# Weight preparation, first-norm statistics and weight save/reload traffic rescheduled across the phases of a macaron FFN–attention–FFN kernel

A Trainium2 kernel in raw Bass, reviewed for correctness before it was run.

## The reference

~~~python
import numpy as np
import jax
import jax.numpy as jnp
def _softmax(x, axis=-1):
    return jax.nn.softmax(x, axis=axis)
def _gelu(x):
    return jax.nn.gelu(x, approximate=True)
def _silu(x):
    return jax.nn.silu(x)
def _sigmoid(x):
    return jax.nn.sigmoid(x)
def _layernorm(x, axis=-1, eps=1e-05):
    m = jnp.mean(x, axis=axis, keepdims=True)
    v = jnp.var(x, axis=axis, keepdims=True)
    return (x - m) / jnp.sqrt(v + eps)
def _scatter_add(tgt, idx, src, axis=0):
    return tgt.at[idx].add(src)
def _segment_sum(src, seg, n):
    return jax.ops.segment_sum(src, seg, n)
kernel_name = 'mk_macaron_d1_jaxref_r4_230e6f'
def setup_inputs(seed: int=0):
    np.random.seed(seed)
    _w = jnp.asarray
    def _L0_attn_setup():
        import jax, jax.numpy as jnp
        import numpy as np
        B, S, D, H = (2, 256, 256, 16)
        DK = D // H
        DE = D // 8
        SCALE = 1.0 / float(np.sqrt(DK))
        def _reference_tuple_inner(X, Wq, Wk, Wv, Wo, We):
            b, s, d = X.shape
            h, dk = (H, d // H)
            ctx = X @ We.T
            influence = jnp.einsum('bqe,bke->bqk', ctx, ctx)
            def heads(W):
                return (X @ W.T).reshape(b, s, h, dk).transpose(0, 2, 1, 3)
            Q, K, V = (heads(Wq), heads(Wk), heads(Wv))
            scores = jnp.einsum('bhqd,bhkd->bhqk', Q, K) * SCALE + 0.1 * influence[:, None]
            attn = jax.nn.softmax(scores, axis=-1)
            out = jnp.einsum('bhqk,bhkd->bhqd', attn, V)
            out = out.transpose(0, 2, 1, 3).reshape(b, s, d) @ Wo.T
            return (out, attn)
        key = jax.random.key(seed)
        ks = jax.random.split(key, 6)
        p = lambda k, shape: jax.random.normal(k, shape, dtype=jnp.float32) * 0.02
        return {'X': jax.random.normal(ks[0], (B, S, D), dtype=jnp.float32), 'Wq': p(ks[1], (D, D)), 'Wk': p(ks[2], (D, D)), 'Wv': p(ks[3], (D, D)), 'Wo': p(ks[4], (D, D)), 'We': p(ks[5], (DE, D))}
    _L0_attn_in = _L0_attn_setup()
    def _L0_ffn_setup():
        import jax, jax.numpy as jnp
        import numpy as np
        BLOCK = 16
        _GRID = jnp.array([0.0, 0.5, 1.0, 1.5, 2.0, 3.0, 4.0, 6.0], dtype=jnp.float32)
        _MID = jnp.array([0.25, 0.75, 1.25, 1.75, 2.5, 3.5, 5.0], dtype=jnp.float32)
        def fp4_quant_dequant(x):
            shape = x.shape
            xb = x.reshape(shape[:-1] + (shape[-1] // BLOCK, BLOCK))
            scale = jnp.max(jnp.abs(xb), axis=-1, keepdims=True) / 6.0
            scale = jnp.maximum(scale, jnp.float32(1e-12))
            xn = xb / scale
            idx = jnp.searchsorted(_MID, jnp.abs(xn))
            q = _GRID[idx] * jnp.sign(xn) * scale
            return q.reshape(shape)
        def fp4_linear(x, w):
            xq = fp4_quant_dequant(x)
            wq = fp4_quant_dequant(w)
            return jnp.einsum('bsk,nk->bsn', xq, wq)
        key = jax.random.key(seed)
        k1, k2, k3, k4 = jax.random.split(key, 4)
        H, I = (256, 704)
        x = jax.random.normal(k1, (4, 1024, H), dtype=jnp.float32)
        w_gate = jax.random.normal(k2, (I, H), dtype=jnp.float32) * 0.02
        w_up = jax.random.normal(k3, (I, H), dtype=jnp.float32) * 0.02
        w_down = jax.random.normal(k4, (H, I), dtype=jnp.float32) * 0.02
        return {'x': x, 'w_gate': w_gate, 'w_up': w_up, 'w_down': w_down}
    _L0_ffn_in = _L0_ffn_setup()
    _d = {'L0_attn_X': _L0_attn_in['X'], 'L0_attn_Wq': _L0_attn_in['Wq'], 'L0_attn_Wk': _L0_attn_in['Wk'], 'L0_attn_Wv': _L0_attn_in['Wv'], 'L0_attn_Wo': _L0_attn_in['Wo'], 'L0_attn_We': _L0_attn_in['We'], 'L0_ffn_w_gate': _L0_ffn_in['w_gate'], 'L0_ffn_w_up': _L0_ffn_in['w_up'], 'L0_ffn_w_down': _L0_ffn_in['w_down']}
    _x0 = _d['L0_attn_X']
    _d['L0_attn_X'] = jax.random.normal(jax.random.fold_in(jax.random.key(seed), 1), (1, 4096, 256), dtype=_x0.dtype)
    del _x0
    return _d
def reference(L0_attn_X, L0_attn_Wq, L0_attn_Wk, L0_attn_Wv, L0_attn_Wo, L0_attn_We, L0_ffn_w_gate, L0_ffn_w_up, L0_ffn_w_down):
    def _L0_attn_ref(X, Wq, Wk, Wv, Wo, We):
        import jax, jax.numpy as jnp
        import numpy as np
        B, S, D, H = (2, 256, 256, 16)
        DK = D // H
        DE = D // 8
        SCALE = 1.0 / float(np.sqrt(DK))
        def _reference_tuple_inner(X, Wq, Wk, Wv, Wo, We):
            b, s, d = X.shape
            h, dk = (H, d // H)
            ctx = X @ We.T
            influence = jnp.einsum('bqe,bke->bqk', ctx, ctx)
            def heads(W):
                return (X @ W.T).reshape(b, s, h, dk).transpose(0, 2, 1, 3)
            Q, K, V = (heads(Wq), heads(Wk), heads(Wv))
            scores = jnp.einsum('bhqd,bhkd->bhqk', Q, K) * SCALE + 0.1 * influence[:, None]
            attn = jax.nn.softmax(scores, axis=-1)
            out = jnp.einsum('bhqk,bhkd->bhqd', attn, V)
            out = out.transpose(0, 2, 1, 3).reshape(b, s, d) @ Wo.T
            return (out, attn)
        return _reference_tuple_inner(X, Wq, Wk, Wv, Wo, We)[0]
    def _L0_ffn_ref(x, w_gate, w_up, w_down):
        import jax, jax.numpy as jnp
        import numpy as np
        BLOCK = 16
        _GRID = jnp.array([0.0, 0.5, 1.0, 1.5, 2.0, 3.0, 4.0, 6.0], dtype=jnp.float32)
        _MID = jnp.array([0.25, 0.75, 1.25, 1.75, 2.5, 3.5, 5.0], dtype=jnp.float32)
        def fp4_quant_dequant(x):
            shape = x.shape
            xb = x.reshape(shape[:-1] + (shape[-1] // BLOCK, BLOCK))
            scale = jnp.max(jnp.abs(xb), axis=-1, keepdims=True) / 6.0
            scale = jnp.maximum(scale, jnp.float32(1e-12))
            xn = xb / scale
            idx = jnp.searchsorted(_MID, jnp.abs(xn))
            q = _GRID[idx] * jnp.sign(xn) * scale
            return q.reshape(shape)
        def fp4_linear(x, w):
            xq = fp4_quant_dequant(x)
            wq = fp4_quant_dequant(w)
            return jnp.einsum('bsk,nk->bsn', xq, wq)
        gate = fp4_linear(x, w_gate)
        y = fp4_linear(x, w_up)
        h = jax.nn.silu(gate) * y
        return fp4_linear(h, w_down)
    x = L0_attn_X
    x = x + 0.5 * _L0_ffn_ref(_layernorm(x, axis=-1), L0_ffn_w_gate, L0_ffn_w_up, L0_ffn_w_down)
    x = x + _L0_attn_ref(_layernorm(x, axis=-1), L0_attn_Wq, L0_attn_Wk, L0_attn_Wv, L0_attn_Wo, L0_attn_We)
    x = x + 0.5 * _L0_ffn_ref(_layernorm(x, axis=-1), L0_ffn_w_gate, L0_ffn_w_up, L0_ffn_w_down)
    return x
_drawn_inputs = setup_inputs
def setup_inputs(seed=0):
    import zlib
    import numpy as np
    out = dict(_drawn_inputs(seed))
    spreads = {}
    factors = {'L0_attn_Wq': 8.0,
     'L0_attn_Wk': 8.0,
     'L0_attn_Wv': 8.0,
     'L0_attn_Wo': 8.0,
     'L0_attn_We': 8.0}
    for name, (base, spread) in spreads.items():
        noise = np.random.default_rng([zlib.crc32(name.encode()), seed]).standard_normal(out[name].shape)
        drawn = base * np.exp(spread * noise) if base else spread * noise
        out[name] = jnp.asarray(drawn.astype(out[name].dtype))
    for name, factor in factors.items():
        out[name] = (out[name] * factor).astype(out[name].dtype)
    return out
~~~

## The kernel before

This version passed the check below.

Parts that the change does not touch are left out, as marked.

~~~python
from contextlib import ExitStack, contextmanager
import numpy as np
import concourse.bass as bass
from concourse import mybir
F32 = mybir.dt.float32
F32R = mybir.dt.float32r
I32 = mybir.dt.int32
ALU = mybir.AluOpType
ACT = mybir.ActivationFunctionType
AX = mybir.AxisListType
P = 128
T = 4096
TT = T // P
D = 256
KD = D // P
H = 16
DK = D // H
DE = D // 8
I = 704
HI = I // 2
IP = 768
KI = IP // P
BLK = 16
QB = 512
NQB = T // QB
KT = T // P
QT = QB // P
KB = T // 512
STEPS = H * NQB
EPS = 1e-5
SCALE = DK ** -0.5
ABOVE = 1.0 - 2.0 ** -22
class Chain:
    def __init__(self, eng, sem):
        self.eng, self.sem, self.base, self.n = eng, sem, 0, 0
    def step(self, ins):
        self.n += 1
        ins.then_inc(self.sem, 1)
# ... lines 39 to 59 left out
def blocks_of(ap):
    return ap.rearrange("p (b i) -> p b i", i=BLK)
def spread(ap, nb):
    return ap.unsqueeze(2).to_broadcast([ap.shape[0], nb, BLK])
class Quant:
    def __init__(self, src, nb, small, xn, step):
        self.src, self.nb, self.xn, self.step = src, nb, xn, step
        self.amax, self.scale, self.inv = small[:, 0, :], small[:, 1, :], small[:, 2, :]
QUANT_STEPS = 6
def quant_front(dve, quants):
    for q, chain in quants:
        chain.settle()
# ... lines 72 to 81 left out
    for q, chain in quants:
        chain.settle()
        chain.step(dve.tensor_tensor(blocks_of(q.xn), blocks_of(q.src), spread(q.inv, q.nb), ALU.mult))
    for q, chain in quants:
        chain.settle()
        chain.step(dve.tensor_scalar(q.step.bitcast(I32), q.xn.bitcast(I32), 0x7F800000, None, ALU.bitwise_and))
    last = []
    for q, chain in quants:
        chain.settle()
        last.append(dve.tensor_scalar(q.step, q.step, 1.0, 1.5 * 2.0 ** 22, ALU.max, ALU.mult))
    return last
def quant_back(pool, chain, q, dst, free=None):
    chain(pool.tensor_tensor(q.xn, q.xn, q.step, ALU.add))
    chain(pool.tensor_tensor(q.xn, q.xn, q.step, ALU.subtract))
    if free is not None:
        pool.wait_ge(*free)
    return pool.tensor_tensor(blocks_of(dst), blocks_of(q.xn), spread(q.scale, q.nb), ALU.mult)
def three_products(pe, out, w_hi, w_lo, m_hi, m_lo, start, stop):
    pe.matmul(out, w_hi, m_hi, start=start, stop=False)
    pe.matmul(out, w_hi, m_lo, start=False, stop=False)
    return pe.matmul(out, w_lo, m_hi, start=False, stop=stop)
def weights_phase(nc, sem, weights, ident, sel, x_all, x_in, out_w, dram):
    wg, wu, wd, wq, wk, wv, wo, we = weights
    with ExitStack() as ctx:
        sb = lambda name, shape, dt=F32: ctx.enter_context(nc.sbuf_tensor(name, shape, dt))
        RP = 88
        RT = I // RP
        raw = [sb("raw_gate", [RP, RT * D]), sb("raw_up", [RP, RT * D]), sb("raw_down", [P, KD * IP])]
        xn = [sb(f"w_xn{n}", [P, RT * D]) for n in range(2)]
        step = [sb(f"w_step{n}", [P, RT * D]) for n in range(2)]
        raw_attn = [sb(f"raw_attn{n}", [P, KD, D]) for n in range(4)]
        raw_e = sb("raw_e", [DE, D])
        nbm = RT * D // BLK
        small = [sb(f"w_small{n}", [P, 3, nbm]) for n in range(2)]
        quants = []
        for m in range(3):
            rows, nb = raw[m].shape[0], raw[m].shape[1] // BLK
            quants.append(Quant(raw[m][:, :], nb, small[m % 2][0:rows, :, 0:nb], xn[m % 2][0:rows, 0:nb * BLK], step[m % 2][0:rows, 0:nb * BLK]))
        ps = [ctx.enter_context(nc.psum_tensor(f"w_ps{n}", [P, 2, 512], F32)) for n in range(4)]
        x_loaded, w_loaded, pad_ready = sem("x_loaded"), [sem(f"w_loaded{n}") for n in range(8)], sem("pad_ready")
        ident_ready, w_chain, w_front, w_back = sem("ident_ready"), sem("w_chain"), sem("w_front"), sem("w_back")
        w_turned, w_hi_ready, w_lo_ready, w_saved = sem("w_turned"), sem("w_hi_ready"), sem("w_lo_ready"), sem("w_saved")
        w_pool = sem("w_pool")
        units = []
        for m, (hi, lo, at) in enumerate([(out_w["gu_hi"], out_w["gu_lo"], 0), (out_w["gu_hi"], out_w["gu_lo"], I)]):
            for k in range(KD):
                turns = [(raw[m][:, t * D + k * P:t * D + (k + 1) * P], RP, t // 4, (t % 4) * RP) for t in range(RT)]
                cols = slice(at, at + I)
                units.append((("ffn", m), turns, lambda q: q[:, 0:2, 0:HI],
                              hi[:, k, cols].rearrange("p (a b) -> p a b", a=2), lo[:, k, cols].rearrange("p (a b) -> p a b", a=2)))
        for k in range(0, KI, 4):
            n = min(4, KI - k)
            turns = [(raw[2][:, r * IP + (k + j) * P:r * IP + (k + j + 1) * P], P, j // 2, (j % 2) * D + r * P)
                     for j in range(n) for r in range(KD)]
            units.append((("ffn", 2), turns, lambda q, n=n: q[:, 0:n // 2, :],
                          out_w["d_hi"][:, k:k + n, :].rearrange("p (a b) c -> p a (b c)", b=2),
                          out_w["d_lo"][:, k:k + n, :].rearrange("p (a b) c -> p a (b c)", b=2)))
        for m, name in enumerate(["q", "k", "v", "o"]):
            turns = [(raw_attn[m][:, r, k * P:(k + 1) * P], P, 0, k * D + r * P) for k in range(KD) for r in range(KD)]
            units.append((("attn", 3 + m), turns, lambda q: q[:, 0, :],
                          out_w[name + "_hi"].rearrange("p a b -> p (a b)"), out_w[name + "_lo"].rearrange("p a b -> p (a b)")))
        turns = [(raw_e[:, k * P:(k + 1) * P], DE, 0, k * DE) for k in range(KD)]
        units.append((("attn", 7), turns, lambda q: q[:, 0, 0:KD * DE].rearrange("p (a b) -> p a b", a=KD),
                      out_w["e_hi"][:, :, 0:DE], out_w["e_lo"][:, :, 0:DE]))
        with nc.Block() as block:
            @block.sync
            def _(sp):
                sp.dma_start(raw[0][:, :].rearrange("p (t d) -> p t d", d=D), wg.rearrange("(t p) d -> p t d", p=RP)).then_inc(w_loaded[0], 16)
                sp.dma_start(raw[1][:, :].rearrange("p (t d) -> p t d", d=D), wu.rearrange("(t p) d -> p t d", p=RP)).then_inc(w_loaded[1], 16)
                sp.dma_start(raw[2][:, :].rearrange("p (r i) -> p r i", r=KD)[:, :, 0:I], wd.rearrange("(r p) i -> p r i", p=P)).then_inc(w_loaded[2], 16)
                for m, w in enumerate([wq, wk, wv, wo]):
                    sp.dma_start(raw_attn[m][:, :, :], w.rearrange("(r p) d -> p r d", p=P)).then_inc(w_loaded[3 + m], 16)
                sp.dma_start(raw_e[:, :], we).then_inc(w_loaded[7], 16)
                xv = x_in.rearrange("a (t p) d -> p (a t) d", p=P)
                for c in range(4):
                    sp.dma_start(x_all[:, c * 8:(c + 1) * 8, :], xv[:, c * 8:(c + 1) * 8, :]).then_inc(x_loaded, 16)
                sp.wait_ge(w_hi_ready, len(units))
                sp.wait_ge(w_lo_ready, len(units))
                for name in dram:
                    sp.dma_start(dram[name], out_w[name][:, :, :].bitcast(F32)).then_inc(w_saved, 16)
                sp.wait_ge(w_saved, 16 * len(dram))
                sp.wait_ge(x_loaded, 64)
            @block.gpsimd
            def _(pool):
                pool.memset(raw[2][:, :].rearrange("p (r i) -> p r i", r=KD)[:, :, I:IP], 0.0).then_inc(pad_ready, 1)
                for name in ("e_hi", "e_lo"):
                    pool.memset(out_w[name][:, :, DE:P].bitcast(F32), 0.0).then_inc(pad_ready, 1)
                pool.memset(ident[:, :], 0.0).then_inc(ident_ready, 1)
                pool.memset(sel[:, :], 0.0).then_inc(ident_ready, 1)
                pool.wait_ge(ident_ready, 2)
                pool.affine_select(out=ident[:, :], in_=ident[:, :], compare_op=ALU.not_equal, fill=1.0,
                                   base=0, pattern=[[-1, P]], channel_multiplier=1).then_inc(ident_ready, 1)
                for j in range(4):
                    pool.affine_select(out=sel[:, :], in_=sel[:, :], compare_op=ALU.not_equal, fill=1.0,
                                       base=-32 * j, pattern=[[-1, 32]], channel_multiplier=1).then_inc(ident_ready, 1)
                    pool.wait_ge(ident_ready, 4 + j)
                chain = Chain(pool, w_pool)
                for m in range(3):
                    pool.wait_ge(w_front, m + 1)
                    quant_back(pool, chain, quants[m], raw[m][:, :]).then_inc(w_back, 1)
            @block.vector
            def _(dve):
                chain = Chain(dve, w_chain)
                for m in range(3):
                    dve.wait_ge(w_loaded[m], 16)
                    if m == 2:
                        dve.wait_ge(pad_ready, 1)
                        dve.wait_ge(w_back, 1)
                    quant_front(dve, [(quants[m], chain)])[0].then_inc(w_front, 1)
                for u, (_, _, view, hi, lo) in enumerate(units):
                    dve.wait_ge(w_hi_ready, u + 1)
                    dve.tensor_tensor(lo, view(ps[u % 4]), hi.bitcast(F32), ALU.subtract).then_inc(w_lo_ready, 1)
            @block.tensor
            def _(pe):
                pe.wait_ge(ident_ready, 3)
                for u, ((kind, m), turns, *_) in enumerate(units):
                    if kind == "ffn":
                        pe.wait_ge(w_back, m + 1)
                    else:
                        pe.wait_ge(w_loaded[m], 16)
                    if u >= 4:
                        pe.wait_ge(w_lo_ready, u - 3)
                    for src, rows, bank, col in turns:
                        last = pe.transpose(ps[u % 4][:, bank, col:col + rows], src, ident[0:rows, 0:rows])
                    last.then_inc(w_turned, 1)
            @block.scalar
            def _(act):
                for u, (_, _, view, hi, lo) in enumerate(units):
                    act.wait_ge(w_turned, u + 1)
                    act.activation(hi, view(ps[u % 4]), ACT.Copy).then_inc(w_hi_ready, 1)
def norm_scales(dve, link, norm, var_ready, root_ready):
    stats, mean, var, tmp, rstd, root = norm
    me, mo = stats[:, :, 1], stats[:, :, 4]
    link(dve.tensor_tensor(mean, me, mo, ALU.add))
    link(dve.tensor_scalar(mean, mean, 0.5, None, ALU.mult))
    link(dve.tensor_tensor(tmp, me, mo, ALU.subtract))
    link(dve.tensor_tensor(tmp, tmp, tmp, ALU.mult))
    link(dve.tensor_tensor(var, stats[:, :, 2], stats[:, :, 5], ALU.add))
    link(dve.tensor_scalar(var, var, 1.0 / D, EPS, ALU.mult, ALU.add))
    dve.scalar_tensor_tensor(out=var, in0=tmp, scalar=0.25, in1=var, op0=ALU.mult, op1=ALU.add).then_inc(var_ready, 1)
    dve.wait_ge(var_ready, 1)
    dve.wait_ge(root_ready, 1)
    link(dve.reciprocal(rstd, root))
    link(dve.tensor_tensor(tmp, rstd, rstd, ALU.mult))
    link(dve.tensor_tensor(tmp, tmp, var, ALU.mult))
    link(dve.tensor_scalar(tmp, tmp, -0.5, 1.5, ALU.mult, ALU.add))
    return dve.tensor_tensor(rstd, rstd, tmp, ALU.mult)
def ffn_phase(nc, sem, tag, x_all, norm, ident, w_dram, w, out):
    stats, mean, var, tmp, rstd, root = norm
    with ExitStack() as ctx:
        sb = lambda name, shape, dt=F32: ctx.enter_context(nc.sbuf_tensor(name + tag, shape, dt))
        pb = lambda name, shape: ctx.enter_context(nc.psum_tensor(name + tag, shape, F32))
        sm = lambda name: sem(name + tag)
        NX, NH = D // BLK, I // BLK
        xh, xq = sb("xh", [P, D]), sb("xq", [P, D])
        h = sb("h", [P, I])
        hq, sg = sb("hq", [P, IP]), sb("sg", [P, I])
        x_quant = [Quant(xh[:, :], NX, sb(f"x_small{n}", [P, 3, NX]), sb(f"x_xn{n}", [P, D])[:, :], sb(f"x_step{n}", [P, D])[:, :]) for n in range(2)]
        h_quant = [Quant(h[:, :], NH, sb(f"h_small{n}", [P, 3, NH]), sb(f"h_xn{n}", [P, I])[:, :], sb(f"h_step{n}", [P, I])[:, :]) for n in range(2)]
        xt_hi, xt_lo = sb("xt_hi", [P, KD, P], F32R), sb("xt_lo", [P, KD, P], F32R)
        ht_hi, ht_lo = sb("ht_hi", [P, KI, P], F32R), sb("ht_lo", [P, KI, P], F32R)
        g_ps = pb("g_ps", [P, 4, 512])
        ht_ps = pb("ht_ps", [P, 2, 512])
        xt_ps = pb("xt_ps", [P, 512])
        y_ps = pb("y_ps", [P, 512])
        ht_view = ht_ps[:, :, 0:3 * P]
        three = lambda a: a[:, :, :].rearrange("p (a b) c -> p a (b c)", a=2)
        reload, stats_ready, var_ready, root_ready, rstd_ready = sm("reload"), sm("stats_ready"), sm("var_ready"), sm("root_ready"), sm("rstd_ready")
        norm_chain, x_chain, h_chain, pool_chain, pad = sm("norm_chain"), sm("x_chain"), sm("h_chain"), sm("pool_chain"), sm("pad")
        xn_ready, xq_ready, xt_ready, xhi_ready, xlo_ready = sm("xn_ready"), sm("xq_ready"), sm("xt_ready"), sm("xhi_ready"), sm("xlo_ready")
        gu_ready, sg_ready, h_ready, hn_ready, hq_ready = sm("gu_ready"), sm("sg_ready"), sm("h_ready"), sm("hn_ready"), sm("hq_ready")
        ht_ready, hhi_ready, hlo_ready, dn_ready, x_done, stored = sm("ht_ready"), sm("hhi_ready"), sm("hlo_ready"), sm("dn_ready"), sm("x_done"), sm("stored")
        def run(eng, rounds, chains=()):
            first, last = 2, TT - 4
            for t in range(first):
                rounds(t, t % 2)
            with eng.Fori(first, last, 2) as t, ExitStack() as counts:
                for chain, per in chains:
                    counts.enter_context(chain.counting(t, first, last, per))
                for n in range(2):
                    rounds(t + n, n)
            for t in range(last, TT + 2):
                rounds(t, t % 2)
        with nc.Block() as block:
            @block.sync
            def _(sp):
                for name in w_dram:
                    sp.dma_start(w[name][:, :, :].bitcast(F32), w_dram[name]).then_inc(reload, 16)
                if out is not None:
                    ov = out.rearrange("a (t p) d -> (a t) p d", p=P)
                    with sp.Fori(0, TT) as t:
                        sp.wait_ge(x_done, t + 1)
                        sp.dma_start(ov[t], x_all[:, t, :]).then_inc(stored, 16)
                    sp.wait_ge(stored, 16 * TT)
                else:
                    sp.wait_ge(x_done, TT)
            @block.gpsimd
            def _(pool):
                chain = Chain(pool, pool_chain)
                pool.memset(hq[:, I:IP], 0.0).then_inc(pad, 1)
                def x_back(t, n):
                    pool.wait_ge(xn_ready, t + 1)
                    quant_back(pool, chain, x_quant[n], xq[:, :], None if is_first(t) else (xt_ready, t)).then_inc(xq_ready, 1)
                def h_back(t, n):
                    pool.wait_ge(hn_ready, t + 1)
                    quant_back(pool, chain, h_quant[n], hq[:, 0:I], None if is_first(t) else (ht_ready, t)).then_inc(hq_ready, 1)
                def rounds(t, n):
                    if exists(t + 3):
                        x_back(t + 3, 1 - n)
                    if exists(t):
                        h_back(t, n)
                for t in range(3):
                    x_back(t, t % 2)
                run(pool, rounds, [(chain, 4)])
            @block.vector
            def _(dve):
                if out is None:
                    with dve.Fori(0, TT) as t:
                        dve.bn_stats(stats[:, t, :], x_all[:, t, :]).then_inc(stats_ready, 1)
                    dve.wait_ge(stats_ready, TT)
                norm_scales(dve, Chain(dve, norm_chain), norm, var_ready, root_ready).then_inc(rstd_ready, 1)
                dve.wait_ge(rstd_ready, 1)
                xc, hc = Chain(dve, x_chain), Chain(dve, h_chain)
                def x_norm(t):
                    xc.step(dve.tensor_scalar(xh[:, :], x_all[:, t, :], mean[:, bass.ds(t, 1)], rstd[:, bass.ds(t, 1)],
                                              ALU.subtract, ALU.mult))
                def x_lo(t):
                    dve.wait_ge(xhi_ready, t + 1)
                    if not is_first(t):
                        dve.wait_ge(gu_ready, t)
                    dve.tensor_tensor(xt_lo[:, :, :].rearrange("p a b -> p (a b)"), xt_ps[:, 0:D],
# ... lines 313 to 326 left out
                def statistics(t):
                    dve.wait_ge(x_done, t + 1)
                    dve.bn_stats(stats[:, t, :], x_all[:, t, :]).then_inc(stats_ready, 1)
                def rounds(t, n):
                    if exists(t):
# ... lines 332 to 342 left out
                    if exists(t):
# ... lines 344 to 346 left out
                        quants.append((h_quant[n], hc))
                    last = quant_front(dve, quants)
                    if exists(t):
                        last.pop().then_inc(hn_ready, 1)
                    if exists(t + 3):
                        last.pop().then_inc(xn_ready, 1)
                    if exists(t - 2):
                        residual(t - 2)
                        if out is None:
                            statistics(t - 2)
                for t in range(3):
                    x_norm(t)
                    if t >= 2:
                        dve.wait_ge(xq_ready, t - 1)
                    quant_front(dve, [(x_quant[t % 2], xc)])[0].then_inc(xn_ready, 1)
                x_lo(0)
                run(dve, rounds, [(xc, 1 + QUANT_STEPS), (hc, QUANT_STEPS)])
                if out is None:
                    dve.wait_ge(stats_ready, 2 * TT)
            @block.scalar
            def _(act):
                act.wait_ge(var_ready, 1)
                act.activation(root, var, ACT.Sqrt).then_inc(root_ready, 1)
                def x_hi(t):
                    act.wait_ge(xt_ready, t + 1)
                    if not is_first(t):
                        act.wait_ge(gu_ready, t)
                    act.activation(xt_hi[:, :, :].rearrange("p a b -> p (a b)"), xt_ps[:, 0:D], ACT.Copy).then_inc(xhi_ready, 1)
                def silu(t):
                    act.wait_ge(gu_ready, t + 1)
                    if not is_first(t):
                        act.wait_ge(h_ready, t)
                    act.activation(sg[:, :].rearrange("p (a b) -> p a b", a=2), g_ps[:, 0:2, 0:HI], ACT.Silu).then_inc(sg_ready, 1)
                def h_hi(t):
                    act.wait_ge(ht_ready, t + 1)
                    if not is_first(t):
                        act.wait_ge(dn_ready, t)
                    act.activation(three(ht_hi), ht_view, ACT.Copy).then_inc(hhi_ready, 1)
# ... lines 385 to 396 left out
            def _(pe):
# ... lines 398 to 414 left out
                def turn_h(t):
                    pe.wait_ge(hq_ready, t + 1)
                    if not is_first(t):
                        pe.wait_ge(hlo_ready, t)
                    for k in range(KI):
                        last = pe.transpose(ht_ps[:, k // 3, (k % 3) * P:(k % 3 + 1) * P], hq[:, k * P:(k + 1) * P], ident[:, :])
                    last.then_inc(ht_ready, 1)
                def down(t):
                    pe.wait_ge(hlo_ready, t + 1)
                    if not is_first(t):
                        pe.wait_ge(x_done, t)
                    for k in range(KI):
                        last = three_products(pe, y_ps[:, 0:D], ht_hi[:, k, :], ht_lo[:, k, :], w["d_hi"][:, k, :], w["d_lo"][:, k, :],
                                              k == 0, k == KI - 1)
                    last.then_inc(dn_ready, 1)
                pe.wait_ge(pad, 1)
                if w_dram:
                    pe.wait_ge(reload, 16 * len(w_dram))
                turn_x(0)
                gate_up(0)
                turn_x(1)
                def rounds(t, n):
                    if exists(t + 1):
                        gate_up(t + 1)
# ... lines 439 to 445 left out
def projection_phase(nc, sem, x_all, norm, ident, w, v_all, scratch):
    stats, mean, var, tmp, rstd, root = norm
    with ExitStack() as ctx:
        sb = lambda name, shape, dt=F32: ctx.enter_context(nc.sbuf_tensor(name, shape, dt))
# ... lines 450 to 452 left out
        xt_ps = ctx.enter_context(nc.psum_tensor("p_xt_ps", [P, KD, QB], F32))
        out_ps = ctx.enter_context(nc.psum_tensor("p_out_ps", [P, 6, 512], F32))
# ... lines 455 to 457 left out
        PROD = [("q", 0, SCALE, 0), ("q", P, SCALE, 1), ("k", 0, 1.0, 2), ("k", P, 1.0, 3), ("e", 0, 1.0, 4)]
        SPLITS = [(0, SCALE, 0), (1, SCALE, 1), (2, 1.0, 2), (3, 1.0, 3), (4, 1.0, 4), (4, 0.1, 5)]
        NP = 7
        NS = len(SPLITS)
        SAVES = 14
        with nc.Block() as block:
            @block.sync
            def _(sp):
                with sp.Fori(0, NQB) as b:
# ... lines 467 to 469 left out
                    for r in range(2):
                        rows = slice(r * P, (r + 1) * P)
                        sp.dma_start(scratch["q_hi"][rows, cols], s_hi[:, r, :].bitcast(F32)).then_inc(saved, 16)
                        sp.dma_start(scratch["q_lo"][rows, cols], s_lo[:, r, :].bitcast(F32)).then_inc(saved, 16)
                        sp.dma_start(scratch["k_hi"][rows, cols], s_hi[:, 2 + r, :].bitcast(F32)).then_inc(saved, 16)
                        sp.dma_start(scratch["k_lo"][rows, cols], s_lo[:, 2 + r, :].bitcast(F32)).then_inc(saved, 16)
                    for r, (kh, qh) in enumerate([(s_hi, s_hi), (s_lo, s_hi), (s_hi, s_lo)]):
                        rows = slice(r * DE, (r + 1) * DE)
                        sp.dma_start(scratch["c_key"][rows, cols], kh[0:DE, 4, :].bitcast(F32)).then_inc(saved, 16)
                        sp.dma_start(scratch["c_query"][rows, cols], qh[0:DE, 5, :].bitcast(F32)).then_inc(saved, 16)
                sp.wait_ge(saved, 16 * SAVES * NQB)
            @block.vector
            def _(dve):
                link = Chain(dve, chain)
                norm_scales(dve, link, norm, var_ready, root_ready).then_inc(rstd_ready, 1)
                dve.wait_ge(rstd_ready, 1)
                def block_of(b, first):
                    if not first:
# ... lines 488 to 507 left out
            def _(act):
                act.wait_ge(var_ready, 1)
                act.activation(root, var, ACT.Sqrt).then_inc(root_ready, 1)
                def block_of(b, first):
                    act.wait_ge(xt_ready, b + 1)
# ... lines 513 to 563 left out
FINE = 4
COARSE = 2
RING = 8
GROUP = 4
NG = KT // GROUP
TURN_AT = 28
FINISH_AT = 8
PAUSES = (11,)
def attention_phase(nc, sem, sel, ident, v_all, attn, scratch):
    with ExitStack() as ctx:
        sb = lambda name, shape, dt=F32: ctx.enter_context(nc.sbuf_tensor(name, shape, dt))
# ... lines 575 to 585 left out
        fine = [ctx.enter_context(nc.psum_tensor(f"fine{n}", [P, QB], F32)) for n in range(FINE)]
        coarse = [ctx.enter_context(nc.psum_tensor(f"coarse{n}", [P, 512], F32)) for n in range(COARSE)]
        o_ps = ctx.enter_context(nc.psum_tensor("o_ps", [P, QB], F32))
        misc = ctx.enter_context(nc.psum_tensor("misc", [P, 512], F32))
        o_fin = misc[:, 0:QT * 32].rearrange("p (q i) -> p q i", q=QT)
        m_ps = coarse[0][0:2, :]
        M_ROWS = slice(32, 34)
# ... lines 593 to 601 left out
        P_LEAD, V_LEAD, F_LEAD, N_LEAD, O_LEAD = FINE, RING // GROUP, 1, 1, 1
        K_DMAS, Q_DMAS, MQ_DMAS = 48, 64, 48
# ... lines 604 to 615 left out
        with nc.Block() as block:
# ... lines 617 to 634 left out
            def _(sp):
                def load_keys(n, head):
                    rows = bass.ds(head * DK, DK)
                    sp.dma_start(key_a[n][0:DK, :].bitcast(F32), scratch["k_hi"][rows, :]).then_inc(k_loaded[n], 16)
                    sp.dma_start(key_a[n][DK:2 * DK, :].bitcast(F32), scratch["k_lo"][rows, :]).then_inc(k_loaded[n], 16)
                    sp.dma_start(key_b[n][0:DK, :].bitcast(F32), scratch["k_hi"][rows, :]).then_inc(k_loaded[n], 16)
                def where(s):
                    if isinstance(s, int):
                        return slice(s // NQB * DK, (s // NQB + 1) * DK), slice(s % NQB * QB, (s % NQB + 1) * QB)
                    return bass.ds((s // NQB) % H * DK, DK), bass.ds(s % NQB * QB, QB)
                def load_operand_a(n, buffers, s, loaded):
                    rows, cols = where(s)
                    sp.dma_start(buffers[n][0:DK, :].bitcast(F32), scratch["q_hi"][rows, cols]).then_inc(loaded[n], 16)
                    sp.dma_start(buffers[n][DK:2 * DK, :].bitcast(F32), scratch["q_hi"][rows, cols]).then_inc(loaded[n], 16)
                    sp.dma_start(buffers[n][2 * DK:P, :].bitcast(F32), scratch["c_query"][:, cols]).then_inc(loaded[n], 16)
                def load_queries(n, s):
                    rows, cols = where(s)
                    load_operand_a(n, query_a, s, q_loaded)
                    sp.dma_start(query_b[n][0:DK, :].bitcast(F32), scratch["q_lo"][rows, cols]).then_inc(q_loaded[n], 16)
                sp.wait_ge(filled, 10)
                load_keys(0, 0)
# ... lines 656 to 785 left out
            def _(dve):
# ... lines 787 to 810 left out
                def body(hp, u, half, kp, last_keys, unless_first, next_head):
                    s = dve.snap(2 * u + half)
                    for idx in range(QT * KB):
                        reduce_max(s + 1, idx)
                        if idx == 13:
                            if unless_first is None:
                                normalise(s - 1)
                            else:
                                with dve.If(unless_first):
                                    normalise(s - 1)
                    max_rows(s + 1, 1 - half)
                steps(dve, body)
                normalise(STEPS - 1)
def output_phase(nc, sem, x_all, norm, ident, w_dram, w, attn):
    stats = norm[0]
    with ExitStack() as ctx:
        sb = lambda name, shape, dt=F32: ctx.enter_context(nc.sbuf_tensor(name, shape, dt))
        rows = sb("o_rows", [P, QT, D])
        at_hi, at_lo = sb("o_at_hi", [P, KD, QB], F32R), sb("o_at_lo", [P, KD, QB], F32R)
        at_ps = ctx.enter_context(nc.psum_tensor("o_at_ps", [P, KD, QB], F32))
        y_ps = ctx.enter_context(nc.psum_tensor("o_y_ps", [P, QT, D], F32))
        reload, rows_ready, at_ready, ahi_ready, alo_ready = sem("o_reload"), sem("o_rows_ready"), sem("o_at_ready"), sem("o_ahi_ready"), sem("o_alo_ready")
        y_ready, x_done, stats_done = sem("o_y_ready"), sem("o_x_done"), sem("o_stats_done")
        av = attn[:, QT * DK:].rearrange("p (h t i) -> p h t i", h=H, i=DK)
        def blocks(eng, body):
            body(0, True)
            with eng.Fori(1, NQB) as b:
                body(b, False)
        with nc.Block() as block:
            @block.sync
            def _(sp):
                for name in w_dram:
                    sp.dma_start(w[name][:, :, :].bitcast(F32), w_dram[name]).then_inc(reload, 16)
                sp.wait_ge(reload, 16 * len(w_dram))
            @block.scalar
            def _(act):
                def body(b, first):
                    if not first:
                        act.wait_ge(at_ready, b)
                    for j in range(QT):
                        last = act.activation(rows[:, j, :].rearrange("p (h i) -> p h i", h=H), av[:, :, b * QT + j, :], ACT.Copy)
                    last.then_inc(rows_ready, 1)
                    act.wait_ge(at_ready, b + 1)
                    if not first:
                        act.wait_ge(y_ready, b)
                    act.activation(at_hi[:, :, :], at_ps[:, :, :], ACT.Copy).then_inc(ahi_ready, 1)
                blocks(act, body)
            @block.tensor
            def _(pe):
                pe.wait_ge(reload, 16 * len(w_dram))
                def body(b, first):
                    pe.wait_ge(rows_ready, b + 1)
# ... lines 863 to 879 left out
            def _(dve):
                def body(b, first):
# ... lines 882 to 889 left out
                    for j in range(QT):
                        dve.bn_stats(stats[:, b * QT + j, :], x_all[:, b * QT + j, :]).then_inc(stats_done, 1)
                blocks(dve, body)
                dve.wait_ge(stats_done, TT)
def macaron_kernel(nc, x, wq, wk, wv, wo, we, w_gate, w_up, w_down, out):
    with ExitStack() as ctx:
        sem = lambda name: ctx.enter_context(nc.semaphore(name))
        def sbufs(stack, shapes):
            return {name: stack.enter_context(nc.sbuf_tensor(name, shape, dt)) for name, (shape, dt) in shapes.items()}
        FFN_W = {"gu_hi": ([P, KD, 2 * I], F32R), "gu_lo": ([P, KD, 2 * I], F32R), "d_hi": ([P, KI, D], F32R), "d_lo": ([P, KI, D], F32R)}
        OUT_W = {"o_hi": ([P, KD, D], F32R), "o_lo": ([P, KD, D], F32R)}
        ATTN_W = {f"{n}_{part}": ([P, KD, P if n == "e" else D], F32R) for n in "qkve" for part in ("hi", "lo")}
        dram = {name: nc.dram_tensor("saved_" + name, shape, F32, kind="Internal").ap() for name, (shape, dt) in {**FFN_W, **OUT_W}.items()}
        scratch = {name: nc.dram_tensor("scratch_" + name, [rows, T], F32, kind="Internal").ap()
                   for name, rows in [("q_hi", D), ("q_lo", D), ("k_hi", D), ("k_lo", D), ("c_key", 3 * DE), ("c_query", 3 * DE)]}
        keep = sbufs(ctx, {"x_all": ([P, TT, D], F32), "ident": ([P, P], F32), "sel": ([P, 32], F32), "stats": ([P, TT, 6], F32),
                           "mean": ([P, TT], F32), "var": ([P, TT], F32), "tmp": ([P, TT], F32), "rstd": ([P, TT], F32), "root": ([P, TT], F32)})
        x_all, ident, sel = keep["x_all"], keep["ident"], keep["sel"]
        norm = (keep["stats"], *(keep[n][:, :] for n in ("mean", "var", "tmp", "rstd", "root")))
        with ExitStack() as values:
            v_all = values.enter_context(nc.sbuf_tensor("v_all", [P, H, TT, DK], F32))
            with ExitStack() as attn_w:
                w = sbufs(attn_w, ATTN_W)
                with ExitStack() as ffn_w:
                    wf = sbufs(ffn_w, FFN_W)
                    with ExitStack() as out_w:
                        wo_split = sbufs(out_w, OUT_W)
                        weights_phase(nc, sem, (w_gate, w_up, w_down, wq, wk, wv, wo, we), ident, sel, x_all, x, {**w, **wf, **wo_split}, dram)
                    ffn_phase(nc, sem, "_1", x_all, norm, ident, {}, wf, None)
                projection_phase(nc, sem, x_all, norm, ident, w, v_all, scratch)
            with ExitStack() as result:
                attn = result.enter_context(nc.sbuf_tensor("attn", [P, (STEPS + 1) * QT * DK], F32))
                attention_phase(nc, sem, sel, ident, v_all, attn, scratch)
                with ExitStack() as out_w:
                    output_phase(nc, sem, x_all, norm, ident, {n: dram[n] for n in OUT_W}, {n: out_w.enter_context(nc.sbuf_tensor(n + "_2", *OUT_W[n])) for n in OUT_W}, attn)
        with ExitStack() as ffn_w:
            ffn_phase(nc, sem, "_2", x_all, norm, ident, {n: dram[n] for n in FFN_W}, {n: ffn_w.enter_context(nc.sbuf_tensor(n + "_2", *FFN_W[n])) for n in FFN_W}, out)
INS = ["L0_attn_X", "L0_attn_Wq", "L0_attn_Wk", "L0_attn_Wv", "L0_attn_Wo", "L0_attn_We", "L0_ffn_w_gate", "L0_ffn_w_up", "L0_ffn_w_down"]
def kernel(**inputs):
    import concourse.bacc as bacc
    from concourse.bass_utils import run_bass_kernel_spmd
    nc = bacc.Bacc("TRN2", target_bir_lowering=False, num_devices=1)
    arrays, args = {}, []
    for name in INS:
        a = np.ascontiguousarray(inputs[name])
        arrays[f"in_{name}"] = a
        args.append(nc.dram_tensor(f"in_{name}", a.shape, mybir.dt.from_np(a.dtype), kind="ExternalInput").ap())
    args.append(nc.dram_tensor("out_x", (1, T, D), F32, kind="ExternalOutput").ap())
# ... lines 938 to 940 left out
~~~

## The change

The change shortens the serial parts at the phase boundaries. The weights phase gives each FFN matrix its own quantisation scratch, moves the down matrix's last quantisation steps from GpSimd to the vector engine, and computes the first layer-norm statistics as each quarter of x arrives. The stores of the split weights to DRAM are no longer awaited before the first FFN but at its end. The second FFN's weights are prefetched during the output projection, so that FFN starts with them already on chip.

~~~diff
--- before.py
+++ after.py
@@ -99,30 +99,31 @@
 def three_products(pe, out, w_hi, w_lo, m_hi, m_lo, start, stop):
     pe.matmul(out, w_hi, m_hi, start=start, stop=False)
     pe.matmul(out, w_hi, m_lo, start=False, stop=False)
     return pe.matmul(out, w_lo, m_hi, start=False, stop=stop)
-def weights_phase(nc, sem, weights, ident, sel, x_all, x_in, out_w, dram):
+def weights_phase(nc, sem, weights, ident, sel, x_all, x_in, stats, out_w, dram, w_saved):
     wg, wu, wd, wq, wk, wv, wo, we = weights
     with ExitStack() as ctx:
         sb = lambda name, shape, dt=F32: ctx.enter_context(nc.sbuf_tensor(name, shape, dt))
         RP = 88
         RT = I // RP
         raw = [sb("raw_gate", [RP, RT * D]), sb("raw_up", [RP, RT * D]), sb("raw_down", [P, KD * IP])]
-        xn = [sb(f"w_xn{n}", [P, RT * D]) for n in range(2)]
-        step = [sb(f"w_step{n}", [P, RT * D]) for n in range(2)]
+        xn = [sb(f"w_xn{n}", [P, RT * D]) for n in range(3)]
+        step = [sb(f"w_step{n}", [P, RT * D]) for n in range(3)]
         raw_attn = [sb(f"raw_attn{n}", [P, KD, D]) for n in range(4)]
         raw_e = sb("raw_e", [DE, D])
         nbm = RT * D // BLK
-        small = [sb(f"w_small{n}", [P, 3, nbm]) for n in range(2)]
+        small = [sb(f"w_small{n}", [P, 3, nbm]) for n in range(3)]
         quants = []
         for m in range(3):
             rows, nb = raw[m].shape[0], raw[m].shape[1] // BLK
-            quants.append(Quant(raw[m][:, :], nb, small[m % 2][0:rows, :, 0:nb], xn[m % 2][0:rows, 0:nb * BLK], step[m % 2][0:rows, 0:nb * BLK]))
+            quants.append(Quant(raw[m][:, :], nb, small[m][0:rows, :, 0:nb], xn[m][0:rows, 0:nb * BLK], step[m][0:rows, 0:nb * BLK]))
         ps = [ctx.enter_context(nc.psum_tensor(f"w_ps{n}", [P, 2, 512], F32)) for n in range(4)]
-        x_loaded, w_loaded, pad_ready = sem("x_loaded"), [sem(f"w_loaded{n}") for n in range(8)], sem("pad_ready")
+        X_LOADS = 4
+        x_loaded, w_loaded, pad_ready = [sem(f"x_loaded{n}") for n in range(X_LOADS)], [sem(f"w_loaded{n}") for n in range(8)], sem("pad_ready")
         ident_ready, w_chain, w_front, w_back = sem("ident_ready"), sem("w_chain"), sem("w_front"), sem("w_back")
-        w_turned, w_hi_ready, w_lo_ready, w_saved = sem("w_turned"), sem("w_hi_ready"), sem("w_lo_ready"), sem("w_saved")
-        w_pool = sem("w_pool")
+        w_turned, w_hi_ready, w_lo_ready = sem("w_turned"), sem("w_hi_ready"), sem("w_lo_ready")
+        w_pool, w_dve_back, x_stats = sem("w_pool"), sem("w_dve_back"), sem("x_stats")
         units = []
         for m, (hi, lo, at) in enumerate([(out_w["gu_hi"], out_w["gu_lo"], 0), (out_w["gu_hi"], out_w["gu_lo"], I)]):
             for k in range(KD):
                 turns = [(raw[m][:, t * D + k * P:t * D + (k + 1) * P], RP, t // 4, (t % 4) * RP) for t in range(RT)]
@@ -152,16 +153,15 @@
                 for m, w in enumerate([wq, wk, wv, wo]):
                     sp.dma_start(raw_attn[m][:, :, :], w.rearrange("(r p) d -> p r d", p=P)).then_inc(w_loaded[3 + m], 16)
                 sp.dma_start(raw_e[:, :], we).then_inc(w_loaded[7], 16)
                 xv = x_in.rearrange("a (t p) d -> p (a t) d", p=P)
-                for c in range(4):
-                    sp.dma_start(x_all[:, c * 8:(c + 1) * 8, :], xv[:, c * 8:(c + 1) * 8, :]).then_inc(x_loaded, 16)
+                for c in range(X_LOADS):
+                    tiles = slice(c * TT // X_LOADS, (c + 1) * TT // X_LOADS)
+                    sp.dma_start(x_all[:, tiles, :], xv[:, tiles, :]).then_inc(x_loaded[c], 16)
                 sp.wait_ge(w_hi_ready, len(units))
                 sp.wait_ge(w_lo_ready, len(units))
                 for name in dram:
                     sp.dma_start(dram[name], out_w[name][:, :, :].bitcast(F32)).then_inc(w_saved, 16)
-                sp.wait_ge(w_saved, 16 * len(dram))
-                sp.wait_ge(x_loaded, 64)
             @block.gpsimd
             def _(pool):
                 pool.memset(raw[2][:, :].rearrange("p (r i) -> p r i", r=KD)[:, :, I:IP], 0.0).then_inc(pad_ready, 1)
                 for name in ("e_hi", "e_lo"):
@@ -175,9 +175,9 @@
                     pool.affine_select(out=sel[:, :], in_=sel[:, :], compare_op=ALU.not_equal, fill=1.0,
                                        base=-32 * j, pattern=[[-1, 32]], channel_multiplier=1).then_inc(ident_ready, 1)
                     pool.wait_ge(ident_ready, 4 + j)
                 chain = Chain(pool, w_pool)
-                for m in range(3):
+                for m in range(2):
                     pool.wait_ge(w_front, m + 1)
                     quant_back(pool, chain, quants[m], raw[m][:, :]).then_inc(w_back, 1)
             @block.vector
             def _(dve):
@@ -185,18 +185,26 @@
                 for m in range(3):
                     dve.wait_ge(w_loaded[m], 16)
                     if m == 2:
                         dve.wait_ge(pad_ready, 1)
-                        dve.wait_ge(w_back, 1)
                     quant_front(dve, [(quants[m], chain)])[0].then_inc(w_front, 1)
+                dve.wait_ge(w_front, 3)
+                quant_back(dve, Chain(dve, w_dve_back), quants[2], raw[2][:, :]).then_inc(w_dve_back, 1)
+                for c in range(X_LOADS):
+                    dve.wait_ge(x_loaded[c], 16)
+                    for t in range(c * TT // X_LOADS, (c + 1) * TT // X_LOADS):
+                        dve.bn_stats(stats[:, t, :], x_all[:, t, :]).then_inc(x_stats, 1)
                 for u, (_, _, view, hi, lo) in enumerate(units):
                     dve.wait_ge(w_hi_ready, u + 1)
                     dve.tensor_tensor(lo, view(ps[u % 4]), hi.bitcast(F32), ALU.subtract).then_inc(w_lo_ready, 1)
+                dve.wait_ge(x_stats, TT)
             @block.tensor
             def _(pe):
                 pe.wait_ge(ident_ready, 3)
                 for u, ((kind, m), turns, *_) in enumerate(units):
-                    if kind == "ffn":
+                    if kind == "ffn" and m == 2:
+                        pe.wait_ge(w_dve_back, 3)
+                    elif kind == "ffn":
                         pe.wait_ge(w_back, m + 1)
                     else:
                         pe.wait_ge(w_loaded[m], 16)
                     if u >= 4:
@@ -225,9 +233,9 @@
     link(dve.tensor_tensor(tmp, rstd, rstd, ALU.mult))
     link(dve.tensor_tensor(tmp, tmp, var, ALU.mult))
     link(dve.tensor_scalar(tmp, tmp, -0.5, 1.5, ALU.mult, ALU.add))
     return dve.tensor_tensor(rstd, rstd, tmp, ALU.mult)
-def ffn_phase(nc, sem, tag, x_all, norm, ident, w_dram, w, out):
+def ffn_phase(nc, sem, tag, x_all, norm, ident, reload, w, out, w_saved):
     stats, mean, var, tmp, rstd, root = norm
     with ExitStack() as ctx:
         sb = lambda name, shape, dt=F32: ctx.enter_context(nc.sbuf_tensor(name + tag, shape, dt))
         pb = lambda name, shape: ctx.enter_context(nc.psum_tensor(name + tag, shape, F32))
@@ -245,9 +253,9 @@
         xt_ps = pb("xt_ps", [P, 512])
         y_ps = pb("y_ps", [P, 512])
         ht_view = ht_ps[:, :, 0:3 * P]
         three = lambda a: a[:, :, :].rearrange("p (a b) c -> p a (b c)", a=2)
-        reload, stats_ready, var_ready, root_ready, rstd_ready = sm("reload"), sm("stats_ready"), sm("var_ready"), sm("root_ready"), sm("rstd_ready")
+        stats_ready, var_ready, root_ready, rstd_ready = sm("stats_ready"), sm("var_ready"), sm("root_ready"), sm("rstd_ready")
         norm_chain, x_chain, h_chain, pool_chain, pad = sm("norm_chain"), sm("x_chain"), sm("h_chain"), sm("pool_chain"), sm("pad")
         xn_ready, xq_ready, xt_ready, xhi_ready, xlo_ready = sm("xn_ready"), sm("xq_ready"), sm("xt_ready"), sm("xhi_ready"), sm("xlo_ready")
         gu_ready, sg_ready, h_ready, hn_ready, hq_ready = sm("gu_ready"), sm("sg_ready"), sm("h_ready"), sm("hn_ready"), sm("hq_ready")
         ht_ready, hhi_ready, hlo_ready, dn_ready, x_done, stored = sm("ht_ready"), sm("hhi_ready"), sm("hlo_ready"), sm("dn_ready"), sm("x_done"), sm("stored")
@@ -264,18 +272,17 @@
                 rounds(t, t % 2)
         with nc.Block() as block:
             @block.sync
             def _(sp):
-                for name in w_dram:
-                    sp.dma_start(w[name][:, :, :].bitcast(F32), w_dram[name]).then_inc(reload, 16)
                 if out is not None:
                     ov = out.rearrange("a (t p) d -> (a t) p d", p=P)
                     with sp.Fori(0, TT) as t:
                         sp.wait_ge(x_done, t + 1)
                         sp.dma_start(ov[t], x_all[:, t, :]).then_inc(stored, 16)
                     sp.wait_ge(stored, 16 * TT)
                 else:
                     sp.wait_ge(x_done, TT)
+                    sp.wait_ge(*w_saved)
             @block.gpsimd
             def _(pool):
                 chain = Chain(pool, pool_chain)
                 pool.memset(hq[:, I:IP], 0.0).then_inc(pad, 1)
@@ -294,12 +301,8 @@
                     x_back(t, t % 2)
                 run(pool, rounds, [(chain, 4)])
             @block.vector
             def _(dve):
-                if out is None:
-                    with dve.Fori(0, TT) as t:
-                        dve.bn_stats(stats[:, t, :], x_all[:, t, :]).then_inc(stats_ready, 1)
-                    dve.wait_ge(stats_ready, TT)
                 norm_scales(dve, Chain(dve, norm_chain), norm, var_ready, root_ready).then_inc(rstd_ready, 1)
                 dve.wait_ge(rstd_ready, 1)
                 xc, hc = Chain(dve, x_chain), Chain(dve, h_chain)
                 def x_norm(t):
@@ -361,9 +364,9 @@
                     quant_front(dve, [(x_quant[t % 2], xc)])[0].then_inc(xn_ready, 1)
                 x_lo(0)
                 run(dve, rounds, [(xc, 1 + QUANT_STEPS), (hc, QUANT_STEPS)])
                 if out is None:
-                    dve.wait_ge(stats_ready, 2 * TT)
+                    dve.wait_ge(stats_ready, TT)
             @block.scalar
             def _(act):
                 act.wait_ge(var_ready, 1)
                 act.activation(root, var, ACT.Sqrt).then_inc(root_ready, 1)
@@ -427,10 +430,10 @@
                         last = three_products(pe, y_ps[:, 0:D], ht_hi[:, k, :], ht_lo[:, k, :], w["d_hi"][:, k, :], w["d_lo"][:, k, :],
                                               k == 0, k == KI - 1)
                     last.then_inc(dn_ready, 1)
                 pe.wait_ge(pad, 1)
-                if w_dram:
-                    pe.wait_ge(reload, 16 * len(w_dram))
+                if reload is not None:
+                    pe.wait_ge(*reload)
                 turn_x(0)
                 gate_up(0)
                 turn_x(1)
                 def rounds(t, n):
@@ -820,9 +823,9 @@
                                     normalise(s - 1)
                     max_rows(s + 1, 1 - half)
                 steps(dve, body)
                 normalise(STEPS - 1)
-def output_phase(nc, sem, x_all, norm, ident, w_dram, w, attn):
+def output_phase(nc, sem, x_all, norm, ident, w_dram, w, attn, ffn_dram, ffn_w, ffn_reload):
     stats = norm[0]
     with ExitStack() as ctx:
         sb = lambda name, shape, dt=F32: ctx.enter_context(nc.sbuf_tensor(name, shape, dt))
         rows = sb("o_rows", [P, QT, D])
@@ -840,9 +843,10 @@
             @block.sync
             def _(sp):
                 for name in w_dram:
                     sp.dma_start(w[name][:, :, :].bitcast(F32), w_dram[name]).then_inc(reload, 16)
-                sp.wait_ge(reload, 16 * len(w_dram))
+                for name in ffn_dram:
+                    sp.dma_start(ffn_w[name][:, :, :].bitcast(F32), ffn_dram[name]).then_inc(ffn_reload, 16)
             @block.scalar
             def _(act):
                 def body(b, first):
                     if not first:
@@ -905,26 +909,29 @@
         keep = sbufs(ctx, {"x_all": ([P, TT, D], F32), "ident": ([P, P], F32), "sel": ([P, 32], F32), "stats": ([P, TT, 6], F32),
                            "mean": ([P, TT], F32), "var": ([P, TT], F32), "tmp": ([P, TT], F32), "rstd": ([P, TT], F32), "root": ([P, TT], F32)})
         x_all, ident, sel = keep["x_all"], keep["ident"], keep["sel"]
         norm = (keep["stats"], *(keep[n][:, :] for n in ("mean", "var", "tmp", "rstd", "root")))
+        w_saved, ffn_reload = sem("w_saved"), sem("ffn_reload")
         with ExitStack() as values:
             v_all = values.enter_context(nc.sbuf_tensor("v_all", [P, H, TT, DK], F32))
             with ExitStack() as attn_w:
                 w = sbufs(attn_w, ATTN_W)
                 with ExitStack() as ffn_w:
                     wf = sbufs(ffn_w, FFN_W)
                     with ExitStack() as out_w:
                         wo_split = sbufs(out_w, OUT_W)
-                        weights_phase(nc, sem, (w_gate, w_up, w_down, wq, wk, wv, wo, we), ident, sel, x_all, x, {**w, **wf, **wo_split}, dram)
-                    ffn_phase(nc, sem, "_1", x_all, norm, ident, {}, wf, None)
+                        weights_phase(nc, sem, (w_gate, w_up, w_down, wq, wk, wv, wo, we), ident, sel, x_all, x, keep["stats"],
+                                      {**w, **wf, **wo_split}, dram, w_saved)
+                    ffn_phase(nc, sem, "_1", x_all, norm, ident, None, wf, None, (w_saved, 16 * len(dram)))
                 projection_phase(nc, sem, x_all, norm, ident, w, v_all, scratch)
             with ExitStack() as result:
                 attn = result.enter_context(nc.sbuf_tensor("attn", [P, (STEPS + 1) * QT * DK], F32))
                 attention_phase(nc, sem, sel, ident, v_all, attn, scratch)
-                with ExitStack() as out_w:
-                    output_phase(nc, sem, x_all, norm, ident, {n: dram[n] for n in OUT_W}, {n: out_w.enter_context(nc.sbuf_tensor(n + "_2", *OUT_W[n])) for n in OUT_W}, attn)
-        with ExitStack() as ffn_w:
-            ffn_phase(nc, sem, "_2", x_all, norm, ident, {n: dram[n] for n in FFN_W}, {n: ffn_w.enter_context(nc.sbuf_tensor(n + "_2", *FFN_W[n])) for n in FFN_W}, out)
+                again = lambda shapes: sbufs(result, {n + "_2": s for n, s in shapes.items()})
+                wo_2, wf_2 = again(OUT_W), again(FFN_W)
+                output_phase(nc, sem, x_all, norm, ident, {n: dram[n] for n in OUT_W}, {n: wo_2[n + "_2"] for n in OUT_W}, attn,
+                             {n: dram[n] for n in FFN_W}, {n: wf_2[n + "_2"] for n in FFN_W}, ffn_reload)
+                ffn_phase(nc, sem, "_2", x_all, norm, ident, (ffn_reload, 16 * len(FFN_W)), {n: wf_2[n + "_2"] for n in FFN_W}, out, None)
 INS = ["L0_attn_X", "L0_attn_Wq", "L0_attn_Wk", "L0_attn_Wv", "L0_attn_Wo", "L0_attn_We", "L0_ffn_w_gate", "L0_ffn_w_up", "L0_ffn_w_down"]
 def kernel(**inputs):
     import concourse.bacc as bacc
     from concourse.bass_utils import run_bass_kernel_spmd
~~~

## The check

The check is the build for the chip, then a run in the instruction-level simulator with its race detector on. The run must end, and the outputs must be finite and agree with the reference within bounds. The ways it can end:

A. it passes
B. a data race: two accesses to the same memory (SBUF, PSUM or DRAM) that nothing orders, a PSUM bank conflict among them
C. a semaphore race: a wait that different increments can meet, or an increment or clear that is not ordered with a wait and can change what the wait sees
D. deadlock or hang: instructions wait on each other for ever, whether the build finds the cycle, the simulator stops, or the run times out
E. NaN or inf turns up in an output or on the way
F. wrong values: finite, but they differ from the reference by more than the check allows
G. a read of memory that was never written or still holds another tile's data, or an access out of bounds
H. the build refuses the kernel: no space, an operand or instruction that the hardware rules do not allow, or a check of the builder such as low-precision accumulation
I. the chip stops the program with an error

## The review, before the run

**Least trusted: the stores to `dram` that stay in flight after the weights phase.**

The sync engine issues six stores, `sp.dma_start(dram[name], out_w[name][:, :, :].bitcast(F32)).then_inc(w_saved, 16)`. They run in dict order: `gu_hi, gu_lo, d_hi, d_lo, o_hi, o_lo`. The old code then ran `sp.wait_ge(w_saved, 16 * len(dram))` inside the same block. Now the only wait is `sp.wait_ge(*w_saved)`, after `sp.wait_ge(x_done, TT)` at the end of the first `ffn_phase`.

For the four FFN sources this holds. `wf` belongs to the `ffn_w` stack, which stays open through `ffn_phase(..., "_1", ...)`, and nothing there writes the weights.

For `o_hi` and `o_lo` it does not. `wo_split` belongs to `with ExitStack() as out_w:`, which closes right after `weights_phase`. The `ffn_phase` call sits outside it, so its tensors take the freed bytes.

- Per partition, `o_hi` and `o_lo` are 2×256×4 = 2048 bytes each, placed directly above `wf`.
- `ffn_phase` first allocates `xh` (1024), `xq` (1024) and `h` (2816). `xh` and `xq` cover `o_hi` exactly, and `h` covers all of `o_lo`.
- The writers are `x_norm` on the vector engine (`xh`), `quant_back` on GpSimd (`xq`) and the gate/up result (`h`). None of them waits on `w_saved`.

The block's end orders the engines, not a DMA that the sync engine has only issued. The Trainium skill's page "DMA: Bandwidth & Descriptors" gives the completion semaphore as the ordering an author has.

The overlap is also real in time. The six stores move about 38 KiB × 128 = 4.75 MiB, above 11 µs even at the fabric rate, with `o_hi` and `o_lo` last. Before writing `xh`, the FFN does only a dozen small `[128, 32]` vector operations and one Sqrt. This is a write to SBUF that a pending DMA still reads, with no ordering. Were it not reported, Wo could be saved corrupted and the values would be wrong.

**Checked and found safe**

- `w_dve_back`: two chained steps plus the final `then_inc` make 3, matching `pe.wait_ge(w_dve_back, 3)`. All come from one engine in order.
- Vector `quant_back`: `dve.wait_ge(w_front, 3)` covers the last write of `step`. The settles inside `quant_front` cover `xn` and `scale`.
- Dropping `dve.wait_ge(w_back, 1)` is right, since `xn[m]`, `step[m]` and `small[m]` are now distinct for all three matrices. The pad of `raw[2]` is still guarded by `pad_ready`.
- GpSimd now does m = 0 and 1 only, and the tensor engine waits for `w_back` 1 and 2.
- x loads: one semaphore per quarter, each awaited before its `bn_stats`. `dve.wait_ge(x_stats, TT)` counts 32 increments against 32.
- `stats_ready` now receives 32 increments, from `statistics` only, and the wait is `TT`.
- No cycle: x loads are issued before the sync engine's waits on `w_hi_ready` and `w_lo_ready`. The vector engine reaches the units without needing the tensor engine first.
- PSUM `w_ps`: tensor write, scalar read, vector read and reuse remain chained by `w_turned`, `w_hi_ready` and `w_lo_ready`.
- SBUF space in the weights phase: about 118 KiB live plus 83.5 KiB local is 201.5 KiB, below the 208 KiB usable. The second FFN now also carries `v_all`, `attn` and `wo_2`, and still fits.
- `ffn_reload`: four loads give 64, and the tensor engine waits for 64 before using `wf_2`. `wf_2` lives in `result`, which encloses both calls, so this DMA may safely cross a block boundary.
- Removing the sync engine's wait on `reload` is harmless, as the tensor engine has the same wait.
- DRAM save against reload: the sync engine passes `w_saved` 96 long before the output phase.
- Numerics are unchanged: same operations, different engine and time.

A smaller doubt: `wf_2` covers more of the attention phase's old buffers, and the end of that phase's DMA code is not shown.

Chances: A 5%, B 88%, C 1%, D 1%, E 1%, F 2%, G 1%, H 1%, I 0%.

Forecast: B

## The result

The version read memory that it had not written, or went out of bounds.

~~~text
RuntimeError: Attempt to read data for sbuf tensor o_hi (id: 28) accessed memory that's potentially conflicting with
  - xh_1 (line 240, 
~~~

## The repair

A later version passed the same check. Against the failing version:

~~~diff
--- before.py
+++ after.py
@@ -910,23 +910,21 @@
                            "mean": ([P, TT], F32), "var": ([P, TT], F32), "tmp": ([P, TT], F32), "rstd": ([P, TT], F32), "root": ([P, TT], F32)})
         x_all, ident, sel = keep["x_all"], keep["ident"], keep["sel"]
         norm = (keep["stats"], *(keep[n][:, :] for n in ("mean", "var", "tmp", "rstd", "root")))
         w_saved, ffn_reload = sem("w_saved"), sem("ffn_reload")
         with ExitStack() as values:
             v_all = values.enter_context(nc.sbuf_tensor("v_all", [P, H, TT, DK], F32))
             with ExitStack() as attn_w:
                 w = sbufs(attn_w, ATTN_W)
                 with ExitStack() as ffn_w:
-                    wf = sbufs(ffn_w, FFN_W)
-                    with ExitStack() as out_w:
-                        wo_split = sbufs(out_w, OUT_W)
-                        weights_phase(nc, sem, (w_gate, w_up, w_down, wq, wk, wv, wo, we), ident, sel, x_all, x, keep["stats"],
-                                      {**w, **wf, **wo_split}, dram, w_saved)
+                    wf, wo_split = sbufs(ffn_w, FFN_W), sbufs(ffn_w, OUT_W)
+                    weights_phase(nc, sem, (w_gate, w_up, w_down, wq, wk, wv, wo, we), ident, sel, x_all, x, keep["stats"],
+                                  {**w, **wf, **wo_split}, dram, w_saved)
                     ffn_phase(nc, sem, "_1", x_all, norm, ident, None, wf, None, (w_saved, 16 * len(dram)))
                 projection_phase(nc, sem, x_all, norm, ident, w, v_all, scratch)
             with ExitStack() as result:
                 attn = result.enter_context(nc.sbuf_tensor("attn", [P, (STEPS + 1) * QT * DK], F32))
                 attention_phase(nc, sem, sel, ident, v_all, attn, scratch)
                 again = lambda shapes: sbufs(result, {n + "_2": s for n, s in shapes.items()})
                 wo_2, wf_2 = again(OUT_W), again(FFN_W)
                 output_phase(nc, sem, x_all, norm, ident, {n: dram[n] for n in OUT_W}, {n: wo_2[n + "_2"] for n in OUT_W}, attn,
                              {n: dram[n] for n in FFN_W}, {n: wf_2[n + "_2"] for n in FFN_W}, ffn_reload)
~~~

## Why

The cause is the scope of `wo_split` combined with the wait that was moved. The tensors `o_hi` and `o_lo` are created by `wo_split = sbufs(out_w, OUT_W)`. The `with ExitStack() as out_w:` block holds only that line and the `weights_phase` call. The next statement, `ffn_phase(nc, sem, "_1", ...)`, stands outside it, so both tensors are released before the first FFN allocates anything.

In the passing version this was sound. The sync engine ran `sp.wait_ge(w_saved, 16 * len(dram))` inside the weights block, so all six stores had completed before that block ended. The change removed that line. Its replacement, `sp.wait_ge(*w_saved)`, comes after `sp.wait_ge(x_done, TT)` at the end of the first FFN's sync stream.

The order is then as follows; steps 2 and 3 happen while the kernel is built, when the tensors get their addresses.

1. Sync issues six stores from `out_w[name]` to `dram[name]`, with `o_hi` and `o_lo` last, and ends its part of the block.
2. The `out_w` stack closes and the bytes of `o_hi` and `o_lo` are free.
3. `ffn_phase` allocates from the same place. `xh` takes 256×4 = 1024 bytes per partition and `xq` another 1024, against 2×256×4 = 2048 bytes for `o_hi`.
4. The store of `o_hi` reads its source, and the simulator finds that part of it now holds data written to `xh_1`.

The message says this: a read "for sbuf tensor o_hi" conflicts with "xh_1 (line 240". Counting from the diff's hunk header, line 240 of the failing version is the `sb = lambda` line in `ffn_phase`, through which `xh` is created.

The repair replaces the inner stack with `wf, wo_split = sbufs(ffn_w, FFN_W), sbufs(ffn_w, OUT_W)`. Both sets now live in `ffn_w`, which closes after `ffn_phase`. That phase's sync stream ends by waiting for `w_saved` to reach 16 × 6 = 96, the full count of all six stores. The bytes are therefore reused only after every store has landed. This is a cure: no access is hidden from the checker, and the tensors no longer share bytes while a store is pending. The price is 4096 bytes per partition held through the first FFN. The `weights_phase` call has the same arguments and differs only in indentation.

The repair touches nothing else, and that version passed. So the other parts of the change pass this check as they stand: the third quantisation scratch, the vector engine's `quant_back`, the early `bn_stats`, the per-quarter `x_loaded` semaphores and the prefetch of `wf_2`.

Some points stay open. The message is cut off after its first entry, so it does not show whether `xq_1` was listed too. `o_lo` lies under the start of `h` by the same arithmetic, but the part of the message that is shown says nothing about it. Putting the `w_saved` wait back into the weights block would also order the accesses, at the cost of the overlap; this was not run on top of the changed version.

## On a chip

Yes, it can do harm: if the first FFN writes `xh`, `xq` or `h` before the store has read `o_hi` or `o_lo`, a corrupted Wo is saved and later reloaded for the output projection, and nothing in the code would report it. This rests on the code and on the Trainium skill's page "DMA: Bandwidth & Descriptors", by which only the full completion count shows that a DMA has finished. Whether the timing would go wrong on a given run is not shown.

## The review in hindsight

The review named the cause exactly but chose letter B, and the result is G, to which it gave 1%. The deciding step was to check the scope of each store's source separately: "For the four FFN sources this holds" and "For `o_hi` and `o_lo` it does not". Its arithmetic that `xh` and `xq` cover `o_hi` agrees with the tool, which named `o_hi` and `xh_1`.

The flaw lies in the letter. The review described the fault as "a write to SBUF that a pending DMA still reads" and so expected the race detector to report it. It did not ask which check would fire first. The source belongs to a tensor already released, and its bytes were given to another tensor. The late read met a conflict with `xh_1`, and the simulator refused it at that read.

## What to carry to other kernels

When a DMA's completion wait is moved to a later phase, list every source and destination of that DMA and check that each one's allocation scope reaches past the new wait. Check them one by one: here four of the six sources lived long enough and two did not. An allocation stack that closes between issue and wait frees the bytes for the next phase. The simulator may report this as a read of memory that belongs to another tensor, not as a race.
